# A change to a kernel

A Trainium2 kernel in raw Bass. Each change is traced through the code before it is run; then its result is given, and at the end why.

## The inputs

From the reference program:

~~~python
kernel_name = 'mk_xattn_ffn_d2_seqx_r8_266f6f'
~~~

The reference program's inputs, by name, type and shape:

~~~text
x: float32 [16, 56, 512]
ctx_4096: float32 [16, 1500, 512]
L0_xattn_conv_w: float32 [1, 2, 7]
L0_xattn_bn_gamma: float32 [1]
L0_xattn_bn_beta: float32 [1]
L0_ffn_router_w: float32 [512, 16]
L0_ffn_router_b: float32 [16]
L0_ffn_router_bias: float32 [16]
L0_ffn_ew1: float32 [16, 512, 128]
L0_ffn_eb1: float32 [16, 128]
L0_ffn_ew2: float32 [16, 512, 128]
L0_ffn_eb2: float32 [16, 128]
L0_ffn_ew3: float32 [16, 128, 512]
L0_ffn_eb3: float32 [16, 512]
L0_ffn_sw1: float32 [512, 256]
L0_ffn_sb1: float32 [256]
L0_ffn_sw2: float32 [512, 256]
L0_ffn_sb2: float32 [256]
L0_ffn_sw3: float32 [256, 512]
L0_ffn_sb3: float32 [512]
L1_xattn_Wq: float32 [512, 512]
L1_xattn_bq: float32 [512]
L1_xattn_Wk: float32 [512, 512]
L1_xattn_bk: float32 [512]
L1_ffn_W_base: float32 [512, 512]
L1_ffn_b_base: float32 [512]
L1_ffn_W_gate: float32 [8, 512]
L1_ffn_W_thr: float32 [512]
L1_ffn_b_thr: float32 [1]
L1_ffn_A_w: float32 [8, 16, 512]
L1_ffn_B_w: float32 [8, 512, 16]
~~~

## The kernel

This version passes the check below. Parts that the changes do not touch are left out, as marked.

~~~python
from contextlib import ExitStack
import concourse.bass as bass
from concourse import mybir
F32 = mybir.dt.float32
I32 = mybir.dt.int32
U32 = mybir.dt.uint32
BF16 = mybir.dt.bfloat16
ALU = mybir.AluOpType
ACT = mybir.ActivationFunctionType
AX = mybir.AxisListType
P = 128
BIG = 3.4028235e38
EPS = 1e-5
class Chain:
    def __init__(self, eng, sem, base=0):
        self.eng, self.sem, self.base, self.n = eng, sem, base, 0
    def step(self, ins):
        self.n += 1
        return ins.then_inc(self.sem, 1)
    def settle(self, upto=None):
        self.eng.wait_ge(self.sem, self.base + (self.n if upto is None else upto))
    def link(self, ins):
        self.step(ins)
        self.settle()
def bass_xattn_ffn_layers(nc, A, out):
    x_dram, ctx_dram = A["x"], A["ctx_4096"]
    B, C, D = x_dram.shape
    S = ctx_dram.shape[1]
    KD = D // P
    E, INTER = A["L0_ffn_ew1"].shape[0], A["L0_ffn_ew1"].shape[2]
# ... lines 31 to 35 left out
    QD = 4
    QR = P // QD
# ... lines 38 to 40 left out
    R = 64
    T = B // 2
    TOK = B * R
    HALF = P // 2
    NH = (2 * B * C - E) // HALF + E
    NB = (NH + 1) // 2
    NH = 2 * NB
    STEPS64 = B * C // HALF
    TOPK = 34
    NS = 40
    ES = E + 2
    GR = 4
    E1, RK = A["L1_ffn_A_w"].shape[0], A["L1_ffn_A_w"].shape[1]
    SCALE = float(D) ** -0.5
    ctx = ExitStack()
    with ctx:
        def sb(name, shape, dt=F32):
            return ctx.enter_context(nc.sbuf_tensor(name, shape, dt))
# ... lines 59 to 62 left out
        bank = [PS4[:, r, :] for r in range(QD)] + [t[:, :] for t in PS]
        xnat = sb("xnat", [P, T, D])
        normed = sb("normed", [P, T, D])
        xnT = sb("xnT", [P, KD, TOK])
        spare = xnT[:, :, :].rearrange("p k n -> p (k n)")
        crucial = normed[:, :, :].rearrange("p t d -> p (t d)").rearrange("p (k n) -> p k n", k=KD)
        qT = normed[:, :, :].rearrange("p t d -> p (t d)").rearrange("p (g k n) -> p g k n", k=KD, n=2 * P)
        slots = sb("slots", [P, 4 * SJ * D])
        ew = slots[:, :].rearrange("p (e n) -> p e n", e=E)
        work = sb("work", [P, 7168])
# ... lines 73 to 78 left out
        sw3 = work[:, 2048:3072].rearrange("p (h n) -> p h n", h=2)
# ... lines 80 to 94 left out
        h_shared = [hsh[:, 512 * n:512 * n + 512] for n in range(4)]
# ... lines 96 to 103 left out
        gaterows = hsh[0:E1, P:P + D]
        b12rows = hsh[0:ES, 640:640 + 2 * P].rearrange("e (m n) -> e m n", m=2)
# ... lines 106 to 112 stand in the diff
        SPAD = SJ * P
        above = [t[:, :, :].rearrange("p k n -> p (k n)")[:, SPAD // 2 * n:SPAD // 2 * (n + 1)].bitcast(BF16)
                 for t in (mq, wbT) for n in range(2)]
        uv_rows = hsh[0:1, 1024:1024 + 2 * D].rearrange("p (m n) -> p m n", m=2)
        logitsT = hsh[0:E, 0:TOK]
        partial = [mq[:, :, :].rearrange("p k n -> p (k n)")[:, SPAD + P * n:SPAD + P * (n + 1)].bitcast(BF16) for n in range(2)]
# ... lines 119 to 125 stand in the diff
        past_edge = [tail[:, 312 + 4 * n:316 + 4 * n] for n in range(2)]
        past_least = sb("past_least", [P, KD])
# ... lines 128 to 131 left out
        flag = sb("flag", [1, 1], I32)
        rw = sb("rw", [P, KD, E])
# ... lines 134 to 143 stand in the diff
        steps = route[:, P + T * E:after_steps]
        half_no = route[:, after_steps:after_steps + NH]
        block_no = route[:, after_steps:after_steps + NH:2]
        valid = route[:, after_steps + NH:after_steps + NH + 1]
# ... lines 148 to 154 stand in the diff
        slot_int = tabs[:, 448:448 + 4 * T].bitcast(I32)
        y_row = sb("y_row", [P, 2, T], U32)
        x_row = sb("x_row", [P, NB], U32)
        block_expert = sb("block_expert", [1, NH], I32)
        rb_bc = sb("rb_bc", [P, 2, E])
        cw_bc = sb("cw_bc", [P, 16])
        bthr_bc = sb("bthr_bc", [P, 1])
        cols12 = sb("cols12", [P, 12])
        b12 = sb("b12", [P, 2, ES])
        uv = sb("uv", [P, 2, KD])
        bqk = sb("bqk", [P, KD + 2])
        qbk = sb("qbk", [P, T])
# ... lines 167 to 171 left out
        bnmv = sb("bnmv", [P, T, 2])
        lnv = sb("lnv", [P, T])
# ... lines 174 to 182 stand in the diff
        tv, gm = (zc[:, 32 * n:32 * n + 32].rearrange("p (t a) -> p t a", t=T) for n in range(2))
        pair_tables = tabs[:, 0:2 * T * E].rearrange("p (a n) -> p a n", a=2)
        counted = tabs[:, T * E:2 * T * E]
        picked = tabs[:, 4 * T * E:5 * T * E].rearrange("p (t e) -> p t e", t=T)
        so_far = top[:, :, :].rearrange("p k n -> p (k n)")[:, 0:T * E]
        place, second_gate = (a[:, :, :].rearrange("p k c -> p (k c)")[:, 0:T * E].rearrange("p (t e) -> p t e", t=T) for a in (f1, f2))
        gate = cand[:, :, :].rearrange("p k c -> p (k c)")[:, 0:T * ES].rearrange("p (t e) -> p t e", t=T)
        am = sb("am", [P, 8])
        HG = P + E1 + 1
        gmax = am[:, 5:7]
        STEPS = KD * SG
# ... lines 194 to 200 stand in the diff
        names = """bf_ready ident_loaded edge_ready past_done fb_finished conv_loaded conv_bands gated b12_loaded rows_loaded sums_done partial_ready counts_done cmp_done dve_s pool_sel
            sel_ready flag_ready fb_tp_done fb_evac dve_fb dve_red pool_cr full_ready fsum_done
# ... lines 203 to 221 left out
        def _(sp):
            sp.dma_start(ident[:, :], A["ident"]).then_inc(s["ident_loaded"], 16)
# ... lines 224 to 238 left out
            def row(a):
                return a.rearrange("(a n) -> a n", a=1)
# ... lines 241 to 244 left out
            def constants():
                sp.dma_start(pathmean[:, :], A["pathmean"]).then_inc(s["const_loaded"], 16)
                sp.dma_start(lower[:, :], A["lower"]).then_inc(s["const_loaded"], 16)
                sp.dma_start(reset[:, :], A["reset"]).then_inc(s["const_loaded"], 16)
            def weights(dst, src):
                sp.dma_start(dst, src).then_inc(s["w_loaded"], 16)
            def lora_b():
                for c in range(KD):
                    weights(bw[:, c, :].rearrange("p (e r) -> p e r", e=E1),
# ... lines 254 to 261 stand in the diff
                weights(bthr_bc[:, :], row(A["L1_ffn_b_thr"]).broadcast_to([P, 1]))
            def load(dst, src):
# ... lines 264 to 295 left out
            for e in range(E):
                w12 = ew[:, e, 0:1024].rearrange("p (k m n) -> p k m n", k=KD, m=2)
                for m in range(2):
                    sp.dma_start(w12[:, :, m], A[f"L0_ffn_ew{m + 1}"][e].rearrange("(k p) n -> p k n", p=P)).then_inc(s["ew_loaded"], 16)
                sp.dma_start(ew[:, e, 1024:1536], A["L0_ffn_ew3"][e]).then_inc(s["ew_loaded"], 16)
            sp.wait_ge(s["pre_evac"], PRE_ACT - 2)
            for m in range(2):
                sp.dma_start(sw12[:, :, m * 256:(m + 1) * 256],
                             A[f"L0_ffn_sw{m + 1}"].rearrange("(k p) n -> p k n", p=P)).then_inc(s["sh_loaded"], 16)
            sp.dma_start(sw3, A["L0_ffn_sw3"].rearrange("(h p) n -> p h n", p=P)).then_inc(s["sh_loaded"], 16)
            for m in range(2):
                sp.dma_start(b12_bc[:, :, m * INTER:(m + 1) * INTER],
                             A[f"L0_ffn_eb{m + 1}"].unsqueeze(0).broadcast_to([P, E, INTER])).then_inc(s["b12_loaded"], 16)
            for t in range(T):
                sp.wait_ge(s["ln_ready"], T + t + 1)
                sp.dma_start(xn[t * P:(t + 1) * P, :], normed[:, t, :]).then_inc(s["xn_stored"], 16)
            for n in range(NB):
                sp.wait_ge(s["yb_ready"], n + 1)
                sp.dma_start(ys[n * P:(n + 1) * P, :], yb[n % 4]).then_inc(yb_stored[n % 4], 16)
            sp.wait_ge(s["experts_done"], 1)
            sp.dma_start(base_bc, row(A["L1_ffn_b_base"]).broadcast_to([P, D])).then_inc(s["bias_loaded"], 16)
# ... lines 317 to 331 left out
            for t in range(T):
                sp.wait_ge(s["fin_added"], t + 1)
                for j in range(2):
                    sp.dma_start(out[2 * t + j], xnat[R * j:R * j + C, t, :]).then_inc(s["stored"], 16)
            sp.wait_ge(s["stored"], 32 * T)
        @block.gpsimd
        def _(pool):
# ... lines 339 to 341 left out
            pool.memset(xnat[:, :, :], 0.0).then_inc(s["zeroed"], 1)
            pool.sem_inc(s["pool_sel"], 2)
            pool.wait_ge(s["lnT_evac"], T)
            pool.memset(crucial, 0.0).then_inc(s["zeroed"], 1)
            pool.wait_ge(s["zeroed"], 5)
            def split(b, p):
                pool.wait_ge(s["sel_ready"], b + 1)
                pool.sem_inc(s["wait_over"], 1)
                cols = bass.ds(b * R, C)
# ... lines 351 to 380 left out
        def _(act):
# ... lines 382 to 398 left out
            def past(b, p, k):
# ... lines 400 to 404 left out
                act.activation(signs, ctxT[p][:, k, :], ACT.Sign, bias=edge[p][:, k:k + 1], scale=1.0,
                               accum_out=past_edge[p][:, k:k + 1]).then_inc(s["past_done"], 1)
# ... lines 407 to 437 left out
            with act.If(act.value_load(flag[0:1, 0:1], min_val=0, max_val=1) > 0):
                act.sem_inc(s["fb_evac"], 4)
                with act.Fori(0, T) as i:
                    for p in range(2):
                        act.wait_ge(s["ctxT_free"], 2 * i + p + 1)
                        for g in range(KD * SG):
                            act.wait_ge(s["fb_tp_done"], (2 * i + p) * KD * SG + g + 1)
                            act.activation(ctxT[p][:, g // SG, (g % SG) * GW:(g % SG + 1) * GW],
                                           bank[g % 4][:, 0:GW], ACT.Copy).then_inc(s["fb_evac"], 1)
                act.wait_ge(s["fb_finished"], 1)
            n = [0]
            def pre(dst, src):
                act.activation(dst, src, ACT.Copy).then_inc(s["pre_evac"], 1)
# ... lines 451 to 475 left out
            def gated(h):
                for k in range(2):
                    for b in range(8 * h, 8 * h + 8):
                        rows = xnT[:, k, b * R:(b + 1) * R]
                        gate = (KD + k) * B + b
                        act.activation(rows, rows, ACT.Copy, scale=attA[:, gate:gate + 1]).then_inc(s["gated"], 1)
# ... lines 482 to 492 left out
            for h in range(2):
# ... lines 494 to 498 left out
                act.activation(logitsT[:, 512 * h:512 * (h + 1)], bank[ROUTE_BANK[h]][0:E, :], ACT.Copy).then_inc(s["logits_out"], 1)
            act.wait_ge(s["gates_ready"], 1)
            act.activation(lg2[:, :, :], lg[:, :, :], ACT.Exp).then_inc(s["logits_out"], 1)
            def shared_silu(n):
                act.wait_ge(s["h_done"], n + 1)
                act.activation(h_shared[n], bank[SH_BANK[n]], ACT.Silu,
                               bias=b12[:, 0, (ES - 1) * (n % 2):(ES - 1) * (n % 2) + 1]).then_inc(s["silu_done"], 1)
# ... lines 506 to 509 left out
            def block_copy12(n):
# ... lines 511 to 513 left out
                act.activation(copy12[n % 2].unsqueeze(1), ew[:, bass.ds(e, 1), 0:1024], ACT.Copy).then_inc(s["copy12_ready"], 1)
            def block_xT(n):
# ... lines 516 to 518 left out
                act.activation(xbT[n % 2], bank[5 + n % 2].rearrange("p (k n) -> p k n", k=KD), ACT.Copy).then_inc(s["xbT_ready"], 1)
# ... lines 520 to 522 left out
            def block_hT(n):
# ... lines 524 to 526 left out
                act.activation(hbT[n % 2], bank[7 * (n % 2)][:, 0:INTER], ACT.Copy).then_inc(s["hbT_ready"], 1)
            for n in range(-3, NB):
# ... lines 529 to 531 left out
                if 0 <= n + 2 < NB:
                    block_silu(n + 2)
                if 0 <= n + 1 < NB:
# ... lines 535 to 567 stand in the diff
                                         qT[QR * c:QR * (c + 1), g, :, p * P:(p + 1) * P], ACT.Copy)
                    ins.then_inc(s["qr_ready"], 1)
# ... lines 570 to 572 left out
            def tile_xT(t):
                act.wait_ge(s["last_turned"], t + 1)
# ... lines 575 to 589 stand in the diff
                               bias=am[:, 2:3], scale=SCALE, accum_out=am[:, 7:8]).then_inc(s["exp_done"], 1)
                act.activation(probs[:, :, 0:(QD - 1) * QR].rearrange("p j (r i) -> p r j i", r=QD - 1),
                               PS4[:, 0:QD - 1, 0:SJ * QR].rearrange("p r (j i) -> p r j i", j=SJ), ACT.Exp,
                               bias=am[:, 2:3], scale=SCALE, accum_out=am[:, 3:4]).then_inc(s["exp_done"], 1)
                for g3 in range(SG):
                    act.wait_ge(s["pt_done"], pair * SG + g3 + 1)
                    act.activation(probsT[0:SP, 4 * g3:4 * g3 + 4, :], bank[PT_BANK[g3]][0:SP, :].rearrange("p (j n) -> p j n", j=4),
                                   ACT.Copy).then_inc(s["pt_evac"], 1)
# ... lines 598 to 610 stand in the diff
            for piece in (tile_root, tile_xT, tile_exp, tile_hwT):
                piece(T - 1)
        @block.tensor
        def _(pe):
            pe.sem_inc(s["o_done"], 2)
            pe.sem_inc(s["s_done"], 4)
            def mm(o, l, r, first, last):
                return pe.matmul(o, l, r, start=first, stop=last)
            def ln_turn(stage, tiles=range(T)):
                for t in tiles:
                    pe.wait_ge(s["ln_ready"], stage * T + t + 1)
                    if t >= 4:
                        pe.wait_ge(s["lnT_evac"], stage * T + t - 3)
                    for k in range(KD):
                        ins = pe.transpose(bank[4 + t % 4][:, k * P:(k + 1) * P], normed[:, t, k * P:(k + 1) * P], ident[:, :])
                    ins.then_inc(s["lnT_done"], 1)
# ... lines 627 to 676 left out
            pe.wait_ge(s["lnT_evac"], T)
# ... lines 678 to 682 left out
            mm(bank[4][0:1, 0:1], ones[:, 0:1], fsum[:, :], True, True).then_inc(s["fsum_done"], 1)
# ... lines 684 to 745 left out
            pe.wait_ge(s["w_loaded"], W_LOADS * 16)
# ... lines 747 to 766 left out
            mm(bank[1][:, 0:2], pathmean[:, :], bnmv[:, 0:2, 0], True, True).then_inc(s["bn_a"], 1)
            pe.wait_ge(s["bn_b"], 2)
            mm(bank[1][:, 2:4], pathmean[:, :], sm[:, 0:2], True, True).then_inc(s["bn_a"], 1)
# ... lines 770 to 784 left out
            def route_pair(g):
                pe.wait_ge(s["lnT_evac"], T + 2 * g + 2)
# ... lines 787 to 801 left out
            def real(a):
                return a.rearrange("p (b c) -> p b c", c=R)[:, :, 0:C]
            def shared_hidden(n):
                c, h = n // 2, n % 2
                for m in range(2):
                    for k in range(KD):
# ... lines 808 to 822 stand in the diff
            pe.wait_ge(s["picked_ready"], 1)
            flat = lambda a: a.rearrange("p t e -> p (t e)")
            mm(bank[7][:, 0:T * E], tri, flat(picked), True, False)
            mm(bank[7][:, 0:T * E], ones[:, :], so_far, False, True)
            mm(bank[7][:, T * E:T * E + E], ones[:, :], counted[:, T - 1:T * E:T], True, True).then_inc(s["ranks_done"], 1)
# ... lines 828 to 843 left out
            def block_hidden(n):
# ... lines 845 to 848 left out
                for k in range(KD):
                    cols = slice(k * 2 * INTER, (k + 1) * 2 * INTER)
# ... lines 851 to 855 left out
            def block_out(n):
                pe.wait_ge(s["hbT_ready"], n + 1)
                if n >= 2:
                    pe.wait_ge(s["yb_ready"], n - 1)
# ... lines 860 to 862 left out
                mm(bank[3 + n % 2][HALF:P, :], hbT[n % 2][:, HALF:P], copy3[n % 2], True, True).then_inc(s["yb_done"], 1)
            def block_hT(n):
# ... lines 865 to 867 left out
                pe.transpose(bank[7 * (n % 2)][:, 0:INTER], hb[n % 3][:, 0:INTER], ident[:, :]).then_inc(s["hbT_done"], 1)
# ... lines 869 to 876 left out
            for n in range(-3, NB):
# ... lines 878 to 885 left out
                if 3 <= n + 4 < NB:
                    block_number(n + 4)
            pe.wait_ge(s["yb_done"], NB)
# ... lines 889 to 933 stand in the diff
                    pe.wait_ge(s["qr_ready"], QD * (QD * pair + m // 2 + 1))
                for y in range(2):
                    for a in range(2):
                        rows = slice(R * a, R * a + R)
                        for r in range(QD):
                            lanes = slice(QR * r, QR * (r + 1))
# ... lines 940 to 959 left out
            def tile_hw(t):
                pe.wait_ge(s["hw_ready"], t + 1)
                pe.transpose(bank[6][:, 0:P], last_hw, ident[:, :]).then_inc(s["hwT_done"], 1)
# ... lines 963 to 971 stand in the diff
                        if m == 4:
                            tile_gates(pair - 1)
                if not first:
                    tile_base(pair - 1)
                    tile_low_rank(pair - 1)
                pe.wait_ge(s["exp_done"], 2 * pair + 2)
                for g in range(SG):
                    if g == SG - 1 and not first:
                        pe.wait_ge(s["fin_added"], pair)
                    for q in range(4):
                        ins = pe.transpose(bank[PT_BANK[g]][0:SP, q * P:(q + 1) * P], probs[:, 4 * g + q, 0:SP], ident[:, :])
                    ins.then_inc(s["pt_done"], 1)
                pe.wait_ge(s["o_added"], pair + 1)
                for j in range(SJ):
                    if j % 4 == 0:
                        pe.wait_ge(s["pt_evac"], pair * SG + j // 4 + 1)
                    for a in range(2):
                        rows = slice(R * a, R * a + R)
                        ins = mm(bank[7][rows, :], probsT[0:SP, j, rows], slot[2 * p + a][0:SP, j, :], j == 0, j == SJ - 1)
                    if j in (3, 7):
# ... lines 992 to 1002 stand in the diff
                piece(T - 1)
        @block.vector
        def _(dve):
            ln = Chain(dve, s["dve_ln"])
            def layernorm(stage, stats=True):
# ... lines 1008 to 1017 left out
                for t in range(T):
                    dve.tensor_scalar(normed[:, t, :], xnat[:, t, :], bnmv[:, t, 0:1], lnr[:, t:t + 1],
                                      ALU.subtract, ALU.mult).then_inc(s["ln_ready"], 1)
# ... lines 1021 to 1023 left out
            dve.tensor_copy(identb[:, :], ident[:, :]).then_inc(s["bf_ready"], 1)
# ... lines 1025 to 1064 left out
            def picks(b, p):
                dve.wait_ge(s["pool_sel"], b + 1)
                over_wait()
                dve.tensor_tensor(sel[p][:, :, :], ctxT[p][:, :, 0:C], bc(ladder[p][:, :, 0], C), ALU.is_ge).then_inc(s["sel_ready"], 1)
# ... lines 1069 to 1079 left out
                def step(n, h, between=None):
                    w = 4 >> n
                    ks = slice(2 * h, 2 * h + 2)
                    counts = bank[6 + h][:, 0:2]
                    dve.wait_ge(s["counts_done"], b * HALVES + 2 * n + h + 1)
                    ch.step(dve.tensor_scalar(okay[:, ks], counts, TOPK - 0.5, None, ALU.is_lt))
                    judged = ch.n
                    if pieces:
                        pieces.pop(0)()
                    if between:
                        between(ch, 1 - p, sorted_to[0])
                        sorted_to[0] = ch.n
                    ch.settle(judged)
                    over_wait()
                    ch.step(dve.copy_predicated(ladder[p][:, ks, 0:w], okay[:, ks].unsqueeze(2).broadcast_to([P, 2, w]),
                                                ladder[p][:, ks, w:2 * w]))
                    halved = ch.n
                    ch.step(dve.copy_predicated(thr_ns[p][:, 1, ks], okay[:, ks], counts))
                    ch.settle(halved)
# ... lines 1099 to 1155 left out
            with dve.If(dve.value_load(flag[0:1, 0:1], min_val=0, max_val=1) > 0):
                fb0 = Chain(dve, s["fb_done"])
                fb0.link(dve.tensor_tensor(xnT[:, :, :], xnT[:, :, :], crucial, ALU.add))
                with dve.Fori(0, T) as i:
                    for p in range(2):
# ... lines 1161 to 1189 left out
                        cols = bass.ds(b * R, C)
# ... lines 1191 to 1353 left out
            for c in range(0, 2 * T, 4):
                dve.tensor_tensor(at_pos[:, c:c + 4], slot_pos[:, c:c + 4].unsqueeze(2).broadcast_to([P, 4, P]),
                                  pos_no.unsqueeze(1).broadcast_to([P, 4, P]), ALU.is_equal).then_inc(s["slots_ready"], 1)
# ... lines 1357 to 1368 left out
            dve.tensor_copy(x_row[:, :], bank[7][:, 256:256 + NB]).then_inc(s["x_rows_ready"], 1)
# ... lines 1370 to 1372 left out
            def shared_product(n):
                e = slice((ES - 1) * (n % 2), (ES - 1) * (n % 2) + 1)
                dve.wait_ge(s["silu_done"], n + 1)
                dve.scalar_tensor_tensor(out=h_shared[n], in0=bank[SH_BANK[n] + 1], scalar=b12[:, 1, e],
                                         in1=h_shared[n], op0=ALU.add, op1=ALU.mult).then_inc(s["hT_ready"], 1)
# ... lines 1378 to 1385 left out
            def block_sum_bias(n):
# ... lines 1387 to 1389 left out
                for a in range(2):
                    rows = slice(HALF * a, HALF * a + HALF)
                    dve.tensor_tensor(hb[n % 3][rows].unsqueeze(1), bank[1 + n % 2][rows, 0:2 * INTER].unsqueeze(1),
                                      b12_bc[rows, bass.ds(experts[2 * n + a], 1), :], ALU.add).then_inc(s["hb_summed"], 1)
# ... lines 1394 to 1396 left out
            def block_y(n):
# ... lines 1398 to 1400 left out
                dve.tensor_copy(yb[n % 4], bank[3 + n % 2]).then_inc(s["yb_ready"], 1)
            def block_copy3(n):
                if n >= 2:
                    dve.wait_ge(s["yb_done"], n - 1)
                dve.tensor_copy(copy3[n % 2].unsqueeze(1), ew[:, bass.ds(experts[2 * n + 1], 1), 1024:1536]).then_inc(s["copy3_ready"], 1)
# ... lines 1406 to 1419 left out
            def pair_norm(g):
# ... lines 1421 to 1426 left out
                dve.wait_ge(s["ln_root"], 3 + g + 1)
                ln.link(dve.reciprocal(lnr[:, pair], lns[:, pair]))
# ... lines 1429 to 1444 stand in the diff
                    rt.link(dve.scalar_tensor_tensor(out=xnat[:, t, :], in0=got[2 * t + c], scalar=gate12[:, c, t:t + 1],
                                                     in1=xnat[:, t, :], op0=ALU.mult, op1=ALU.add))
                dve.sem_inc(s["combined"], 1)
# ... lines 1448 to 1456 stand in the diff
                    lines = slot[2 * p + a].rearrange("p j (y n) -> p j y n", y=KD)[:, :, 2 * (m % 2):2 * (m % 2) + 2, QR * (m // 2):QR * (m // 2) + QR]
                    dve.transpose(turned[2 * (m % 4) + a], lines).then_inc(s["block_turned"], 1)
            tile = Chain(dve, s["dve_fin"])
            def tile_norm(t):
# ... lines 1461 to 1466 left out
                dve.tensor_scalar(last_norm.unsqueeze(1), xnat[:, bass.ds(t, 1), :], bnmv[:, 0, 0:1], lnr[:, 0:1],
                                  ALU.subtract, ALU.mult).then_inc(s["last_ready"], 1)
            def tile_logits(t):
                dve.wait_ge(s["gl_done"], t + 1)
                dve.tensor_copy(last_gl, bank[TAIL_BANK][:, 0:HG]).then_inc(s["gl_copied"], 1)
# ... lines 1472 to 1496 stand in the diff
                dve.wait_ge(s["pool_bias"], t + 1)
# ... lines 1498 to 1504 stand in the diff
                    tile_norm(pair - 1)
                for m in range(4, CH):
                    block_turn(pair, p, m)
                    if not first and m == 6:
                        tile_logits(pair - 1)
# ... lines 1510 to 1515 stand in the diff
                at.settle()
                at.link(dve.tensor_reduce(am[:, 0:1], gmax, AX.X, ALU.max))
                q = qbk[:, bass.ds(pair, 1)]
                at.link(dve.tensor_scalar(am[:, 1:2], am[:, 0:1], q, None, ALU.add))
                dve.tensor_scalar(am[:, 2:3], am[:, 1:2], q, -SCALE, ALU.subtract, ALU.mult).then_inc(s["neg_bias"], 1)
                if not first:
                    tile_add(pair - 1)
                if loads is not None:
                    for a in range(2):
                        dve.wait_ge(cslot_loaded[2 * (1 - p) + a], loads * SLOT_LOADS * 16)
                    for m in range(4):
                        block_turn(pair + 1, 1 - p, m)
                dve.wait_ge(s["exp_done"], 2 * pair + 2)
                at.link(dve.tensor_tensor(am[:, 3:4], am[:, 3:4], am[:, 7:8], ALU.add))
                at.link(dve.reciprocal(am[:, 4:5], am[:, 3:4]))
                dve.wait_ge(s["o_done"], pair + 3)
                xr = xnat[:, bass.ds(pair, 1), :]
                dve.scalar_tensor_tensor(out=xr, in0=bank[7].unsqueeze(1), scalar=am[:, 4:5], in1=xr,
                                         op0=ALU.mult, op1=ALU.add).then_inc(s["o_added"], 1)
                dve.wait_ge(s["o_added"], pair + 2)
                over_wait()
                dve.bn_stats(bnst[:, 0, :], xr).then_inc(s["stats_done"], 1)
                assert first or tile.n == TILE_STEPS, tile.n
            for a in range(2):
# ... lines 1540 to 1550 stand in the diff
            for piece in (tile_norm, tile_logits, tile_weights, tile_products, tile_add):
# ... lines 1552 to 1558 stand in the diff
TILE_STEPS = 2 + 3 + 5 + 6
SORT_STEPS = 2 + 4 + 2 + 1
# ... lines 1561 to 1565 left out
FIRST_ORDER = [0, 3, 6, 9, 1, 4, 7, 10, 2, 5, 8, 11]
FIRST_NEXT = [[], [0, 1, 2, 3], [], [4, 5, 6, 7], [], [8, 9, 10, 11]]
# ... lines 1568 to 1574 stand in the diff
        'L0_ffn_sw1', 'L0_ffn_sb1', 'L0_ffn_sw2', 'L0_ffn_sb2', 'L0_ffn_sw3', 'L0_ffn_sb3', 'L1_xattn_Wq', 'L1_xattn_bq',
        'L1_xattn_Wk', 'L1_xattn_bk', 'L1_ffn_W_base', 'L1_ffn_b_base', 'L1_ffn_W_gate', 'L1_ffn_W_thr', 'L1_ffn_b_thr',
        'L1_ffn_A_w', 'L1_ffn_B_w']
def _constants():
    import numpy as np
    p = np.arange(128)
    first = np.ones((8, 16), np.float32)
    first[:, 0] = 0.0
    low = [np.tril(np.ones((4, 4), np.float32), -1).reshape(-1), first.reshape(-1)]
    reset = np.ones((4, 56), np.float32)
# ... lines 1585 to 1588 left out
    real = p % 64 < 56
    route = np.concatenate([(p[:, None] < p[None, :]).astype(np.float32), np.tile(fresh.reshape(-1), (128, 1)),
                            np.tile(64.0 * np.arange(14), (128, 1)), np.tile(64.0 * np.arange(2 * blocks), (128, 1)),
                            real[:, None], np.where(real, 0, blocks * 128 + 128)[:, None], np.tile(np.arange(128), (128, 1)),
                            np.tile(128 * np.arange(8), (128, 2)) + p[:, None]], 1).astype(np.float32)
    return {"route": route,
            "ident": np.eye(128, dtype=np.float32),
            "pathmean": np.full((128, 128), 1.0 / 128, np.float32),
            "lower": np.tile(np.concatenate(low), (128, 1)),
            "reset": np.tile(reset.reshape(-1), (128, 1))}
def kernel(**inputs):
# ... lines 1600 to 1604 left out
    arrays, A = {}, {}
    given = {n: inputs[n] for n in _INS}
    given.update(_constants())
    for name, v in given.items():
        a = _np.ascontiguousarray(v)
        arrays[f"in_{name}_dram"] = a
        A[name] = nc.dram_tensor(f"in_{name}_dram", a.shape, _mybir.dt.from_np(a.dtype), kind="ExternalInput").ap()
# ... lines 1612 to 1615 left out
~~~

## The check

Each version is built for the chip and then run in the instruction-level simulator with its race detector on. The run must end, and the outputs must be finite and agree with the reference within bounds. A version can fail by a data race, a semaphore race, a deadlock, NaN or inf, wrong values, a read of memory that it has not written, or a refusal by the build. The simulator fills memory that was never written with NaN and refuses most reads of bytes that still belong to an earlier tile.

## Change 1, to the kernel above

~~~diff
--- before.py
+++ after.py
@@ -106,7 +106,6 @@
         probs = spare[:, 1024:1024 + SJ * P].rearrange("p (j n) -> p j n", j=SJ)
         probsT = spare[:, 2560:2560 + SJ * P].rearrange("p (j n) -> p j n", j=SJ)
         mq = sb("mq", [P, KD, D])
-        qr = mq[:, :, :].rearrange("p k (c n) -> p k c n", c=QD)
         wbT = sb("wbT", [P, KD, D])
         agT = sb("agT", [P, KD, P + 9])
         bT = sb("bT", [P, D])
@@ -119,7 +118,12 @@
         identb = sb("identb", [P, P], BF16)
         onesb = sb("onesb", [P, 2], BF16)
         tail = wbT[:, :, :].rearrange("p k n -> p (k n)")[:, SPAD:]
-        cand = sb("cand", [P, KD, C])
+        small_sizes = [KD * C] * 6 + [GR * GR + T * E, 2 * P + T * E + STEPS64 + NH + 2 + 2 * T, 5 * T * E]
+        small = sb("small", [P, sum(small_sizes)])
+        small_at = [sum(small_sizes[:n]) for n in range(len(small_sizes))]
+        parts = [small[:, a:a + n] for a, n in zip(small_at, small_sizes)]
+        qr = small[:, 0:KD * D].rearrange("p (k c n) -> p k c n", k=KD, c=QD)
+        cand = parts[0].rearrange("p (k c) -> p k c", k=KD)
         ladder = [sb("ladder", [P, KD, 16]), tail[:, KD * C:KD * C + KD * 16].rearrange("p (k n) -> p k n", k=KD)]
         shifted = cand[:, :, :].rearrange("p k c -> p (k c)")[:, 0:P + 12]
         edge = [tail[:, 304 + 4 * n:308 + 4 * n] for n in range(2)]
@@ -134,10 +138,10 @@
         ident = sb("ident", [P, P])
         pathmean = sb("pathmean", [P, P])
         ones = sb("ones", [P, P])
-        lower = sb("lower", [P, GR * GR + T * E])
-        reset = sb("reset", [P, KD * C])
-        eb3 = sb("eb3", [E + 1, D])
-        route = sb("route", [P, 2 * P + T * E + STEPS64 + NH + 2 + 2 * T])
+        lower = parts[6]
+        reset = parts[5]
+        eb3 = sb("eb3", [P, D])
+        route = parts[7]
         tri = route[:, 0:P]
         reset8 = route[:, P:P + T * E]
         after_steps = P + T * E + STEPS64
@@ -148,7 +152,7 @@
         pad_row = route[:, after_steps + NH + 1:after_steps + NH + 2]
         pos_no = route[:, after_steps + NH + 2:after_steps + NH + 2 + P]
         token_no = route[:, after_steps + NH + 2 + P:]
-        tabs = sb("tabs", [P, 5 * T * E])
+        tabs = parts[8]
         slot_pos = tabs[:, 384:384 + 4 * T]
         slot_no = tabs[:, 416:416 + 2 * T].rearrange("p (c t) -> p c t", c=2)
         gate12 = tabs[:, 432:432 + 2 * T].rearrange("p (c t) -> p c t", c=2)
@@ -174,9 +178,9 @@
         lns = sb("lns", [P, T])
         lnr = sb("lnr", [P, T])
         top = hsh[:, 1024:1024 + KD * NS].rearrange("p (k n) -> p k n", k=KD)
-        sel = [sb(f"sel{n}", [P, KD, C]) for n in range(2)]
-        f1 = sb("f1", [P, KD, C])
-        f2 = sb("f2", [P, KD, C])
+        sel = [parts[3 + n].rearrange("p (k c) -> p k c", k=KD) for n in range(2)]
+        f1, f2 = (parts[1 + n].rearrange("p (k c) -> p k c", k=KD) for n in range(2))
+        gates9 = sb("gates9", [P, 2, 12])
         s1 = sb("s1", [P, KD])
         sm = sb("sm", [P, 8])
         lg, lg2 = (t[:, :, :].rearrange("p k c -> p (k c)")[:, 0:T * E].rearrange("p (t e) -> p t e", t=T) for t in sel)
@@ -194,7 +198,8 @@
         late = slots[:, SJ * D:]
         slot = [a.rearrange("p (j d) -> p j d", j=SJ) for a in [slots[:, 0:SJ * D]] + [late[:, s * SJ * D:(s + 1) * SJ * D] for s in range(3)]]
         ctxT = [late[:, SJ * D + s * KD * S:SJ * D + (s + 1) * KD * S].rearrange("p (k s) -> p k s", k=KD) for s in range(2)]
-        gateT = work[0:E + 1, 0:TOK]
+        gateT = work[:, 0:2 * P]
+        xT = spare[:, 0:1024].rearrange("p (k n) -> p k n", k=KD)
         q_part = work[:, 3072:3072 + D]
         xn = nc.dram_tensor("xn_rows", (TOK, D), F32, kind="Internal").ap()
         ys = nc.dram_tensor("ys_rows", (NB * P, D), F32, kind="Internal").ap()
@@ -254,8 +259,9 @@
                             A["L1_ffn_B_w"][:, c * P:(c + 1) * P, :].rearrange("e p r -> p e r"))
             def small_weights():
                 weights(rw[:, :, :], A["L0_ffn_router_w"].rearrange("(k p) n -> p k n", p=P))
-                weights(eb3[0:E, :], A["L0_ffn_eb3"])
-                weights(eb3[E:E + 1, :], row(A["L0_ffn_sb3"]))
+                for r in range(QD):
+                    weights(eb3[QR * r:QR * r + E, :], A["L0_ffn_eb3"])
+                    weights(eb3[QR * r + E:QR * r + E + 1, :], row(A["L0_ffn_sb3"]))
                 weights(route[:, :], A["route"])
                 weights(rb_bc[:, 0, :], row(A["L0_ffn_router_b"]).broadcast_to([P, E]))
                 weights(rb_bc[:, 1, :], row(A["L0_ffn_router_bias"]).broadcast_to([P, E]))
@@ -535,33 +541,25 @@
                     block_hT(n + 1)
             for h in range(2):
                 act.wait_ge(s["gateT_done"], h + 1)
-                act.activation(gateT[:, 512 * h:512 * (h + 1)], bank[5 + h][0:E + 1, :], ACT.Copy).then_inc(s["gateT_evac"], 1)
+                act.activation(gateT[:, h * P:(h + 1) * P], bank[5 + h][:, 0:P], ACT.Copy).then_inc(s["gateT_evac"], 1)
             def pair_root(g):
                 act.wait_ge(s["ln_var"], 3 + g + 1)
                 act.activation(lns[:, 2 * g:2 * g + 2], lnv[:, 2 * g:2 * g + 2], ACT.Sqrt).then_inc(s["ln_root"], 1)
-            def pair_xT(g):
-                for t in (2 * g, 2 * g + 1):
-                    act.wait_ge(s["lnT_done"], 2 * T + t + 1)
-                    act.activation(xnT[:, :, t * P:(t + 1) * P], bank[1 + t % 2].rearrange("p (k n) -> p k n", k=KD),
+            def pair_xT(g, first):
+                for a in range(2):
+                    act.wait_ge(s["lnT_done"], 2 * T + 2 * g + a + 1)
+                    act.activation(xT[:, :, a * P:(a + 1) * P], bank[first + a].rearrange("p (k n) -> p k n", k=KD),
                                    ACT.Copy).then_inc(s["lnT_evac"], 1)
-            def pair_q(g):
-                act.wait_ge(s["qbk_ready"], 2 * g + 2)
-                for y in range(KD):
+            def pair_q(g, place, first, ys):
+                for y in ys:
                     act.wait_ge(s["q_done"], KD * g + y + 1)
-                    act.activation(qT[:, g, y, :], bank[6 + y % 2][:, 0:2 * P], ACT.Identity,
+                    act.activation(place[:, y, :], bank[first + y % 2][:, 0:2 * P], ACT.Identity,
                                    bias=uv[:, 1, y:y + 1]).then_inc(s["q_evac"], 1)
             pair_root(0)
-            pair_xT(0)
-            pair_q(0)
+            pair_xT(0, 0)
             pair_root(1)
-            pair_xT(1)
-            pair_q(1)
+            pair_q(0, qT[:, 0], 0, range(KD))
             pair_root(2)
-            pair_xT(2)
-            pair_root(3)
-            pair_q(2)
-            pair_xT(3)
-            pair_q(3)
             def spread(pair, g, p, c):
                 for r in range(QD):
                     ins = act.activation(qr[QR * r:QR * (r + 1), :, c, :].unsqueeze(1),
@@ -575,15 +573,25 @@
                 act.activation(last_xT, bank[TAIL_BANK].rearrange("p (k n) -> p k n", k=KD), ACT.Copy).then_inc(s["last_xT_evac"], 1)
             def tile_exp(t):
                 act.wait_ge(s["w_ready"], t + 1)
-                act.activation(lg2[:, 0, 0:9], lg[:, 0, 0:9], ACT.Exp).then_inc(s["exp9"], 1)
+                act.activation(gates9[:, 1, 0:9], gates9[:, 0, 0:9], ACT.Exp).then_inc(s["exp9"], 1)
             def tile_hwT(t):
                 act.wait_ge(s["hwT_done"], t + 1)
                 act.activation(last_hwT, bank[6][:, 0:P], ACT.Copy).then_inc(s["hwT_evac"], 1)
-            def attention(pair, g, p, last=False, first=False):
+            def attention(pair, g, p, last=False, first=False, prepared=None):
                 if not first:
                     tile_root(pair - 1)
+                if prepared is not None:
+                    pair_xT(prepared, 5)
+                    q_place = qT[:, bass.ds(prepared, 1)].rearrange("p o k n -> p (o k) n")
+                if not first:
                     tile_xT(pair - 1)
+                if prepared is not None:
+                    pair_q(prepared, q_place, 5, (0, 1))
+                if not first:
                     tile_exp(pair - 1)
+                if prepared is not None:
+                    pair_q(prepared, q_place, 5, (2, 3))
+                if not first:
                     tile_hwT(pair - 1)
                 act.wait_ge(s["neg_bias"], pair + 1)
                 act.activation(probs[:, :, (QD - 1) * QR:SP], PS4[:, QD - 1, 0:SJ * LAST].rearrange("p (j i) -> p j i", j=SJ), ACT.Exp,
@@ -598,13 +606,15 @@
                 if not last:
                     for c in range(QD):
                         spread(pair + 1, g, p, c)
-            act.wait_ge(s["q_evac"], T // 2 * KD)
+            act.wait_ge(s["q_evac"], KD)
             for c in range(QD):
                 spread(0, bass.ds(0, 1), 0, c)
-            attention(0, bass.ds(0, 1), 1, first=True)
+                if c == 1:
+                    pair_root(3)
+            attention(0, bass.ds(0, 1), 1, first=True, prepared=1)
             attention(1, bass.ds(1, 1), 0)
             with act.Fori(1, T // 2 - 1) as i:
-                attention(2 * i, bass.ds(i, 1), 1)
+                attention(2 * i, bass.ds(i, 1), 1, prepared=i + 1)
                 attention(2 * i + 1, bass.ds(i + 1, 1), 0)
             attention(T - 2, bass.ds(T // 2 - 1, 1), 1)
             attention(T - 1, None, None, last=True)
@@ -808,15 +818,16 @@
                         ins = mm(real(bank[SH_BANK[n] + m]), sw12[:, k, m * 256 + h * P:m * 256 + (h + 1) * P],
                                  real(xnT[:, k, c * 512:(c + 1) * 512]), k == 0, k == KD - 1)
                 ins.then_inc(s["h_done"], 1)
+            def gate_bias(h):
+                for r in range(QD):
+                    lanes = slice(QR * r, QR * r + E + 1)
+                    mm(bank[4 * h + r], gateT[lanes, h * P:(h + 1) * P], eb3[lanes, :], True, False)
             def shared_out(t):
                 pe.wait_ge(s["hT_ready"], 2 * (t // 4) + 2)
-                if t >= 3:
-                    pe.wait_ge(s["y_added"], t - 2)
-                o = bank[OUT_BANK[t % 3]]
                 cols = slice((t % 4) * P, (t % 4 + 1) * P)
                 for h in range(2):
-                    mm(o, h_shared[2 * (t // 4) + h][:, cols], sw3[:, h, :], h == 0, False)
-                mm(o, gateT[:, t * P:(t + 1) * P], eb3[:, :], False, True).then_inc(s["y_done"], 1)
+                    ins = mm(bank[t], h_shared[2 * (t // 4) + h][:, cols], sw3[:, h, :], False, h == 1)
+                ins.then_inc(s["y_done"], 1)
             pe.wait_ge(s["sh_loaded"], 3 * 16)
             pe.wait_ge(s["lnT_evac"], 2 * T)
             shared_hidden(0)
@@ -889,45 +900,46 @@
             pe.sem_inc(s["experts_done"], 1)
             pe.wait_ge(s["xbT_ready"], NB)
             for h in range(2):
-                for t in range(4 * h, 4 * h + 4):
-                    ins = pe.transpose(bank[5 + h][0:E + 1, (t % 4) * P:(t % 4 + 1) * P], gate[:, t, 1:ES], ident[:, :])
+                for r in range(QD):
+                    ins = mm(bank[5 + h][QR * r:QR * r + E + 1, 0:P], gate[:, 4 * h + r, 1:ES], ident[:, :], True, True)
                 ins.then_inc(s["gateT_done"], 1)
+            pe.wait_ge(s["yb_ready"], NB)
+            pe.wait_ge(s["gateT_evac"], 1)
+            gate_bias(0)
+            for t in range(4):
+                shared_out(t)
             pe.wait_ge(s["gateT_evac"], 2)
-            pe.wait_ge(s["yb_ready"], NB)
-            for k in range(KD):
-                ins = mm(bank[5][:, k * P:(k + 1) * P], uv[:, 0, k:k + 1].broadcast_to([P, P]), ident[:, :], True, True)
-            ins.then_inc(s["qbk_done"], 1)
-            for t in range(5):
-                shared_out(t)
-            def pair_turn(g):
-                for t in (2 * g, 2 * g + 1):
-                    pe.wait_ge(s["ln_ready"], 2 * T + t + 1)
-                    if t >= 2:
-                        pe.wait_ge(s["lnT_evac"], 2 * T + t - 1)
+            gate_bias(1)
+            shared_out(4)
+            def pair_turn(g, first):
+                for a in range(2):
+                    pe.wait_ge(s["ln_ready"], 2 * T + 2 * g + a + 1)
                     for k in range(KD):
-                        ins = pe.transpose(bank[1 + t % 2][:, k * P:(k + 1) * P], normed[:, t, k * P:(k + 1) * P], ident[:, :])
+                        ins = pe.transpose(bank[first + a][:, k * P:(k + 1) * P], normed[:, 2 * g + a, k * P:(k + 1) * P], ident[:, :])
                     ins.then_inc(s["lnT_done"], 1)
-            def pair_q(g):
+            def pair_q(g, first, ys):
                 pe.wait_ge(s["lnT_evac"], 2 * T + 2 * g + 2)
-                for y in range(KD):
-                    if KD * g + y >= 2:
+                for y in ys:
+                    if y >= 2:
                         pe.wait_ge(s["q_evac"], KD * g + y - 1)
                     for k in range(KD):
-                        ins = mm(real(bank[6 + y % 2][:, 0:2 * P]), mq[:, k, y * P:(y + 1) * P],
-                                 real(xnT[:, k, 2 * g * P:2 * (g + 1) * P]), k == 0, k == KD - 1)
+                        ins = mm(real(bank[first + y % 2][:, 0:2 * P]), mq[:, k, y * P:(y + 1) * P], real(xT[:, k, :]),
+                                 k == 0, k == KD - 1)
                     ins.then_inc(s["q_done"], 1)
-            pair_turn(0)
+            def pair_qbk(g, place):
+                pe.wait_ge(s["lnT_evac"], 2 * T + 2 * g + 2)
+                for a in range(2):
+                    for k in range(KD):
+                        ins = mm(place[:, a:a + 1], xT[:, k, a * P:(a + 1) * P], uv[:, 0, k:k + 1], k == 0, k == KD - 1)
+                ins.then_inc(s["qbk_done"], 1)
+            pair_turn(0, 0)
             shared_out(5)
-            pair_q(0)
+            pair_q(0, 0, (0, 1))
             shared_out(6)
-            pair_turn(1)
+            pair_q(0, 0, (2, 3))
             shared_out(7)
-            pair_q(1)
-            for g in range(2, T // 2):
-                pair_turn(g)
-                pair_q(g)
-            pe.wait_ge(s["qbk_ready"], T + 1)
-            pe.wait_ge(s["q_evac"], T // 2 * KD)
+            pe.wait_ge(s["y_added"], 3)
+            pair_qbk(0, bank[2])
             def score(pair, m):
                 pe.wait_ge(s["block_turned"], 2 * (CH * pair + m + 1))
                 if m % 2 == 0:
@@ -963,9 +975,21 @@
             def tile_low_rank(t):
                 pe.wait_ge(s["hwT_evac"], t + 1)
                 mm(bank[TAIL_BANK], last_hwT, bT[:, :], False, True).then_inc(s["fin_done"], 1)
-            def attention(pair, p, first=False):
+            def attention(pair, p, first=False, prepared=None):
                 for m in range(CH):
                     score(pair, m)
+                    if prepared is not None:
+                        if m == 0:
+                            pair_turn(prepared, 5)
+                        if m == 3:
+                            pair_q(prepared, 5, (0, 1))
+                        if m == 5:
+                            pair_q(prepared, 5, (2, 3))
+                        if m == 6:
+                            pe.wait_ge(s["o_added"], pair + 1)
+                            pair_qbk(prepared, bank[7])
+                if prepared is not None:
+                    pe.wait_ge(s["q_evac"], KD * (prepared + 1))
                     if not first:
                         if m == 2:
                             tile_turn(pair - 1)
@@ -992,11 +1016,11 @@
                         ins.then_inc(s[("o_third", "o_two_thirds")[j // 4]], 1)
                 ins.then_inc(s["o_done"], 1)
             pe.sem_inc(s["o_added"], 1)
-            attention(0, 0, first=True)
+            attention(0, 0, first=True, prepared=1)
             attention(1, 1)
-            with pe.Fori(1, T // 2 - 1) as i:
+            for i in range(1, T // 2 - 1):
                 for p in range(2):
-                    attention(2 * i + p, p)
+                    attention(2 * i + p, p, prepared=i + 1 if p == 0 else None)
             attention(T - 2, 0)
             attention(T - 1, 1)
             for piece in (tile_turn, tile_gates, tile_base, tile_low_rank):
@@ -1429,16 +1453,12 @@
                 for t in (2 * g, 2 * g + 1):
                     dve.tensor_scalar(normed[:, t, :], xnat[:, t, :], bnmv[:, t, 0:1], lnr[:, t:t + 1],
                                       ALU.subtract, ALU.mult).then_inc(s["ln_ready"], 1)
-                for t in (2 * g, 2 * g + 1):
-                    dve.wait_ge(s["ln_ready"], 2 * T + t + 1)
-                    if t > 0:
-                        dve.wait_ge(s["qbk_ready"], t)
-                    dve.scalar_tensor_tensor(out=q_part, in0=normed[:, t, :], scalar=1.0, in1=bank[5], op0=ALU.mult, op1=ALU.mult,
-                                             accum_out=qbk[:, t:t + 1]).then_inc(s["qbk_ready"], 1)
-            dve.wait_ge(s["qbk_done"], 1)
+            def pair_qbk(g, place):
+                dve.wait_ge(s["qbk_done"], g + 1)
+                dve.tensor_scalar(qbk[:, bass.ds(2 * g, 2)], place[:, 0:2], bqk[:, 5:6], None, ALU.add).then_inc(s["qbk_ready"], 1)
             for t in range(T):
                 dve.wait_ge(s["y_done"], t + 1)
-                dve.tensor_tensor(xnat[:, t, :], xnat[:, t, :], bank[OUT_BANK[t % 3]], ALU.add).then_inc(s["y_added"], 1)
+                dve.tensor_tensor(xnat[:, t, :], xnat[:, t, :], bank[t], ALU.add).then_inc(s["y_added"], 1)
                 dve.wait_ge(gathered[t], 32)
                 dve.wait_ge(s["y_added"], t + 1)
                 for c in range(2):
@@ -1448,9 +1468,8 @@
                 ln.step(dve.bn_stats(bnst[:, t, :], xnat[:, t, :]))
                 if t % 2 == 1:
                     pair_norm(t // 2)
-            dve.wait_ge(s["qbk_ready"], T)
-            dve.tensor_scalar(qbk[:, :], qbk[:, :], bqk[:, 5:6], None, ALU.add).then_inc(s["qbk_ready"], 1)
-            dve.wait_ge(s["qbk_ready"], T + 1)
+            pair_qbk(0, bank[2])
+            dve.wait_ge(s["qbk_ready"], 1)
             def block_turn(pair, p, m):
                 dve.wait_ge(s["s_done"], CH * pair + m + 1)
                 for a in range(2):
@@ -1472,25 +1491,25 @@
                 dve.wait_ge(s["gl_copied"], t + 1)
                 over_wait()
                 g9 = last_gl[:, P:HG]
-                tile.step(dve.tensor_scalar(lg[:, 0, 8:9], g9[:, 8:9], bthr_bc[:, 0:1], -1.0, ALU.add, ALU.mult))
+                tile.step(dve.tensor_scalar(gates9[:, 0, 8:9], g9[:, 8:9], bthr_bc[:, 0:1], -1.0, ALU.add, ALU.mult))
                 tile.link(dve.tensor_reduce(tv[:, 0, 0:1], g9[:, 0:E1], AX.X, ALU.max))
-                tile.link(dve.tensor_scalar(lg[:, 0, 0:E1], g9[:, 0:E1], tv[:, 0, 0:1], None, ALU.subtract))
+                tile.link(dve.tensor_scalar(gates9[:, 0, 0:E1], g9[:, 0:E1], tv[:, 0, 0:1], None, ALU.subtract))
                 dve.sem_inc(s["w_ready"], 1)
             def tile_weights(t):
                 dve.wait_ge(s["exp9"], t + 1)
-                tile.step(dve.tensor_scalar(tv[:, 0, 2:3], lg2[:, 0, 8:9], 1.0, None, ALU.add))
-                tile.link(dve.tensor_reduce(tv[:, 0, 1:2], lg2[:, 0, 0:E1], AX.X, ALU.add))
+                tile.step(dve.tensor_scalar(tv[:, 0, 2:3], gates9[:, 1, 8:9], 1.0, None, ALU.add))
+                tile.link(dve.tensor_reduce(tv[:, 0, 1:2], gates9[:, 1, 0:E1], AX.X, ALU.add))
                 tile.link(dve.reciprocal(tv[:, 0, 1:3], tv[:, 0, 1:3]))
                 tile.link(dve.tensor_scalar(tv[:, 0, 3:4], tv[:, 0, 2:3], 0.125, None, ALU.mult))
-                tile.link(dve.tensor_scalar(lg[:, 0, 0:E1], lg2[:, 0, 0:E1], tv[:, 0, 1:2], tv[:, 0, 3:4], ALU.mult, ALU.subtract))
+                tile.link(dve.tensor_scalar(gates9[:, 0, 0:E1], gates9[:, 1, 0:E1], tv[:, 0, 1:2], tv[:, 0, 3:4], ALU.mult, ALU.subtract))
             def tile_products(t):
-                tile.link(dve.tensor_scalar(lg[:, 0, 0:E1], lg[:, 0, 0:E1], 0.0, None, ALU.max))
-                tile.link(dve.tensor_reduce(tv[:, 0, 0:1], lg[:, 0, 0:E1], AX.X, ALU.add))
+                tile.link(dve.tensor_scalar(gates9[:, 0, 0:E1], gates9[:, 0, 0:E1], 0.0, None, ALU.max))
+                tile.link(dve.tensor_reduce(tv[:, 0, 0:1], gates9[:, 0, 0:E1], AX.X, ALU.add))
                 tile.link(dve.tensor_scalar(tv[:, 0, 1:2], tv[:, 0, 0:1], 0.0, None, ALU.is_equal))
                 tile.link(dve.tensor_tensor(tv[:, 0, 0:1], tv[:, 0, 0:1], tv[:, 0, 1:2], ALU.add))
                 tile.link(dve.reciprocal(tv[:, 0, 1:2], tv[:, 0, 0:1]))
-                tile.link(dve.tensor_scalar(lg2[:, 0, 0:E1], lg[:, 0, 0:E1], tv[:, 0, 1:2], 2.0, ALU.mult, ALU.mult))
-                w = lg2[:, 0, 0:E1].unsqueeze(2).broadcast_to([P, E1, RK])
+                tile.link(dve.tensor_scalar(gates9[:, 1, 0:E1], gates9[:, 0, 0:E1], tv[:, 0, 1:2], 2.0, ALU.mult, ALU.mult))
+                w = gates9[:, 1, 0:E1].unsqueeze(2).broadcast_to([P, E1, RK])
                 dve.tensor_tensor(last_hw.rearrange("p (e r) -> p e r", e=E1),
                                   last_gl[:, 0:P].rearrange("p (e r) -> p e r", e=E1), w, ALU.mult).then_inc(s["hw_ready"], 1)
             def tile_add(t):
@@ -1498,7 +1517,7 @@
                 dve.wait_ge(s["fin_done"], t + 1)
                 rows = xnat[:, bass.ds(t, 1), :]
                 dve.tensor_tensor(rows, rows, bank[TAIL_BANK].unsqueeze(1), ALU.add).then_inc(s["fin_added"], 1)
-            def attention(pair, p, loads, first=False):
+            def attention(pair, p, loads, first=False, prepared=None):
                 at = Chain(dve, s["dve_at"], pair * 6)
                 tile.n, tile.base = 0, 0 if first else (pair - 1) * TILE_STEPS
                 if not first:
@@ -1510,6 +1529,8 @@
                 if not first:
                     tile_weights(pair - 1)
                     tile_products(pair - 1)
+                if prepared is not None:
+                    pair_qbk(prepared, bank[7])
                 dve.wait_ge(s["s_done"], CH * (pair + 1) + 4)
                 at.step(dve.tensor_reduce(gmax[:, 0:1], PS4[:, 0:QD - 1, 0:SJ * QR], AX.XY, ALU.max))
                 at.step(dve.tensor_reduce(gmax[:, 1:2], bank[QD - 1][:, 0:SJ * LAST], AX.X, ALU.max))
@@ -1540,11 +1561,11 @@
                 dve.wait_ge(cslot_loaded[a], SLOT_LOADS * 16)
             for m in range(4):
                 block_turn(0, 0, m)
-            attention(0, 0, 1, first=True)
+            attention(0, 0, 1, first=True, prepared=1)
             attention(1, 1, 2)
             with dve.Fori(1, T // 2 - 1) as i:
                 for p in range(2):
-                    attention(2 * i + p, p, i + 1 + p)
+                    attention(2 * i + p, p, i + 1 + p, prepared=i + 1 if p == 0 else None)
             attention(T - 2, 0, T // 2)
             attention(T - 1, 1, None)
             tile.n, tile.base = 0, (T - 1) * TILE_STEPS
@@ -1552,7 +1573,6 @@
                 piece(T - 1)
 ROUTE_BANK = (3, 0)
 SH_BANK = (1, 3, 5, 3)
-OUT_BANK = (3, 4, 0)
 PT_BANK = (5, 6, 4)
 TAIL_BANK = 4
 PRE_ACT = 5 + 1 + 1 + 4 + 4 + 2 + 2
@@ -1568,7 +1588,7 @@
 PAST = [[0], [1], [], [2], [3], []]
 CTX_LOADS = 4
 SLOT_LOADS = 8
-W_LOADS = 4 + 4 + 1 + 1 + 2 + 1 + 2
+W_LOADS = 4 + 4 + 1 + 8 + 1 + 2 + 1
 ROW_LOADS = 3 + 1 + 6
 _INS = ['x', 'ctx_4096', 'L0_xattn_conv_w', 'L0_xattn_bn_gamma', 'L0_xattn_bn_beta', 'L0_ffn_router_w', 'L0_ffn_router_b',
         'L0_ffn_router_bias', 'L0_ffn_ew1', 'L0_ffn_eb1', 'L0_ffn_ew2', 'L0_ffn_eb2', 'L0_ffn_ew3', 'L0_ffn_eb3',
~~~

### Trace

1. The diff, in order.
- `qr` leaves `mq` and becomes `small[:, 0:KD*D]`. `cand`, `f1`, `f2`, `sel`, `reset`, `lower`, `route` and `tabs` become parts of `small`.
- `eb3` grows to 128 partitions, and `gates9` is new.
- `gateT` becomes `work[:, 0:2*P]`, and `xT` is `spare[:, 0:1024]`.
- `eb3` is loaded four times, at partitions 32r; `W_LOADS` changes.
- ACT: `gateT_evac` copies of 128 columns; `pair_xT` takes a bank, `pair_q` a bank and a place; `attention` gains `prepared`.
- PE: `gate_bias`, `shared_out` on `bank[t]`, `pair_turn`, `pair_q`, `pair_qbk`; `attention` gains `prepared`; `Fori` becomes `range`.
- DVE: `pair_qbk` replaces the product with bank 5; `gates9` replaces `lg`/`lg2` in the tail; `prepared` is added. `OUT_BANK` goes.

2. Sizes. The constants give C=56, T=8, B=16 (14 steps of 64). `probs` and the 12-entry order fit SJ=12, and `ew` with 1536 columns per expert fits E=16. Parts 0 to 5 end at 6*224=1344. `lower` is 16+128=144, ending at 1488. `route` is 256+128+14+44+2+16=460, ending at 1948. `tabs` is 640, ending at 2588. `qr` covers 0:2048, so it overlays `route` and columns 0:100 of `tabs`. Does that kill live data? `slot_pos`, `gate12` and `slot_int` start at column 384 of `tabs` or later, beyond 2048. `gate` in `cand` is last read by the `gateT` matmuls, and `spread(0, ...)` comes after `q_evac` reaches KD, which follows `gateT_evac` through PE order. The tail's gates moved out to `gates9`. No clash appears in the printed lines.

3. `W_LOADS`: old 4+4+1+1+2+1+2=15, new 4+4+1+8+1+2+1=21. The DMAs on `eb3` went from 2 to 8, so +6. Equal.

4. `gateT` and `gate_bias`. `mm(bank[5 + h][QR * r:QR * r + E + 1, 0:P], ...)` writes 17 partitions at 0, 32, 64, 96. ACT copies all 128 partitions, so are rows 17 to 31 of each quadrant unwritten? Banks 5 and 6 held the `xbT` transposes, read whole as `bank[5 + n % 2]`, so those bytes were written earlier. `gate_bias` reads only `lanes` of 17 rows. The Trainium skill's PSUM page says different row tiles may not write one bank at once; each `r` goes to its own `bank[4 * h + r]`. Its start flag is True and `shared_out` follows with start False in the same bank, one open group per bank. Banks 4 to 7 wait on `gateT_evac` 2 and `yb_ready` NB. Closed.

5. `pair_turn(0, 0)` reuses banks 0 and 1, whose sums DVE reads at t=0 and 1. It waits for `ln_ready` 2T+1, and `pair_norm(0)` runs after t=1's add. `pair_qbk(0, bank[2])` has `pe.wait_ge(s["y_added"], 3)`. Both closed.

6. Pair 0 of attention, `prepared=1`. Could `pair_turn(1, 5)` hit bank 5 before DVE has read tile 5? `score(0, 0)` precedes it and waits for `block_turned`, which DVE issues only after its whole loop over t. ACT does `pair_xT(1, 5)` and `pair_q(1, ...)`; PE sends `q_done` 5 to 8; ACT brings `q_evac` to 8, and PE's `KD * (prepared + 1)` = 8 is met. `pair_qbk(1, bank[7])` waits for `o_added` 1, given by `pe.sem_inc(s["o_added"], 1)`. DVE reads it before its `neg_bias`, and the next writer of bank 7 waits for `exp_done`, which needs `neg_bias`. Pair 0 can finish.

7. Where do the tail pieces stand in PE's `attention` now? The added lines end with
`                if prepared is not None:`
`                    pe.wait_ge(s["q_evac"], KD * (prepared + 1))`
and the next unchanged line is `                    if not first:` at twenty columns. Before the change that line sat in the body of `for m in range(CH)`. The added `if prepared` stands at sixteen columns, the column of the `for`, so it ends the loop, and `if not first:` with its `if m == 2: tile_turn(pair - 1)` and `if m == 4: tile_gates(pair - 1)` now belongs to the new `if`, run once after the loop.

8. Which m does it see there? The last, CH-1. The loop itself has a branch for `m == 6`, and DVE runs `range(4, CH)` with a test for 6, so CH-1 is at least 6, neither 2 nor 4. By hand: pair 0 has `first=True`, nothing due. Pair 1 has `prepared=None`, so the block is skipped. Pair 2 has `prepared=2`, enters with m=CH-1, and calls neither. Pairs T-2 and T-1 have no `prepared`. So `tile_turn` and `tile_gates` are issued only for T-1, after all attention calls.

9. Who waits for them? ACT in attention(1): `tile_root(0)`, then `tile_xT(0)` with `act.wait_ge(s["last_turned"], 1)`. DVE at pair 1, m=6: `tile_logits(0)` with `dve.wait_ge(s["gl_done"], 1)`. The bodies of `tile_turn` and `tile_gates` are left out, but their names and the pieces' order make them the producers of `last_turned` and `gl_done`; a different producer is not printed.

10. Can PE get to its closing `tile_turn(T-1)` and free ACT? In attention(1), `tile_low_rank(0)` has `pe.wait_ge(s["hwT_evac"], 1)`. ACT raises that in `tile_hwT(0)`, after `tile_xT(0)` in its own queue. So PE waits for ACT, ACT for `last_turned`, and DVE for `gl_done`, which only later PE instructions could supply. `exp_done` 4 is blocked likewise. A cycle on every schedule.

11. Other places: PE's `range` unrolling gives integers for `prepared`; the operands are ordinary SBUF and PSUM views; `gates9` columns 0:9 are written by `tile_logits` before `tile_exp` reads them. DVE's `TILE_STEPS` assert still counts 2+3+5+6=16 steps. None of these stops the build.

12. Weighing: the overlays and bank reuse are the more delicate accesses, but nothing printed breaks them before pair 1. The lost `tile_turn` and `tile_gates` calls are certain. The forecast is that the build goes through and the run stalls in attention(1), with PE, ACT and DVE waiting on one another.

Verdict before the run: it deadlocks (chance of passing: 3 in 100).

### Result

The version deadlocked.

~~~text
DeadlockException: Deadlock detected!
simulate(): machine quiescent with 53 timeline(s) still parked — deadlock:
  core 0 I-10303: parked on SemWait { wait: SyncWait { sync_type: semaphore, id: 190, ant_name: Some("o_third"), wait_mode: sem_ge_reg, wait_value: None, wait_reg: Some("SP_tmp_521") }, receive_overhead_ns: 0 }
  core 0 I-10323: parked on SemWait { wait: SyncWait { sync_type: semaphore, id: 217, ant_name: Some("last_ready"), wait_mode: sem_ge_reg, wait_value: None, wait_reg: Some("Pool_tmp_835") }, receive_overhead_ns: 8 }
  core 0 I-2048: parked on SemWait { wait: SyncWait { sync_type: semaphore, id: 218, ant_name: Some("last_turned"), wait_mode: sem_ge_imm, wait_value: Some(1), wait_reg: None }, receive_overhead_ns: 8 }
[cut]
~~~

## Trying a fix

Steps 7 to 10 found it: the added `if prepared` ends PE's `for m in range(CH)`. I-2048, parked on `last_turned` with wait_value 1, is ACT's wait in `tile_xT(0)`. The tail block must return to the loop; the `q_evac` wait belongs after it, before `tile_base`.

~~~diff
--- before.py
+++ after.py
@@ -989,6 +989,4 @@
                             pe.wait_ge(s["o_added"], pair + 1)
                             pair_qbk(prepared, bank[7])
-                if prepared is not None:
-                    pe.wait_ge(s["q_evac"], KD * (prepared + 1))
                     if not first:
                         if m == 2:
@@ -996,4 +994,6 @@
                         if m == 4:
                             tile_gates(pair - 1)
+                if prepared is not None:
+                    pe.wait_ge(s["q_evac"], KD * (prepared + 1))
                 if not first:
                     tile_base(pair - 1)
~~~

PE issues `tile_turn` at m=2 and `tile_gates` at m=4 again, between the prepared pieces at 0, 3, 5 and 6, which matches ACT's order. The `q_evac` wait still guards banks 5 and 6 before the tail and `probs` transposes. The new risk is what the stall hid: pair 2 onward, `qbk` written without a later `qbk_ready` wait, and left-out users of `spare` or `small`. These look ordered, so a pass is likely. Chance of passing: 82 in 100.

The patched version passed the check.

The run confirms that the patched version ends without a deadlock and with right values in the simulator; it was not run on a chip. The patch cures the fault and gives up no printed part of the change: the prepared pieces stay in the loop, and the `q_evac` wait still stands before `tile_base`. The two hunks ran only together. The pass shows no fault from the unwaited `qbk_ready` that the forecast weighed.

## Why change 1 failed

The deciding rule is Python block structure, read from the code: a line at the column of the `for` ends the loop, and the deeper lines below it belong to whatever opened there. Before the change `if not first:` was itself part of the loop body, after `score(pair, m)`, so the two tests saw each m. A chip would likely hang too (not run): the Trainium skill's page on debugging hangs names unsatisfiable semaphore waits as a cause.

The trace in hindsight. The forecast of a deadlock was right. Steps 7 and 8 decided it; step 10 is right that PE cannot reach its closing `tile_turn`, but very likely places PE's stop too late. On DVE the `block_turn` of m=7 in pair 1 stands behind `tile_logits(0)`, and PE's `score(1, 7)` waits for it through `block_turned`. If CH is 8, as `QR * (m // 2)` with QD of 4 suggests, PE stops there, waiting for DVE, before it comes to `tile_low_rank(0)`.

Recounted: `W_LOADS` 21, NH 44, `route` 460, `small` 2588, `TILE_STEPS` 16, `q_evac` 8 for pair 0. Step 9 rested on the left-out bodies of `tile_turn` and `tile_gates`; the parked wait on `last_turned` supports it for `tile_turn`. The shown part of the message has no line identified as PE's, so the exact wait at which PE stops stays unproved. The pass of the patched version supports the closings of steps 2 to 6 in the simulator. The trace named no second fault, and the run of the patched version showed none.

To carry over. When a block is inserted into a Python loop that emits instructions, check which block the unchanged lines below it now belong to, and for each call that drops out find the waits on other engines that it fed.
